# A change to a kernel

A Trainium2 kernel in raw Bass. Each change is traced through the code before it is run; then its result is given, and at the end why.

## The inputs

The reference program's inputs, by name, type and shape:

~~~text
L0_attn_x: float32 [32, 256, 128]
L0_attn_W_in: float32 [512, 128]
L0_attn_conv_w: float32 [256, 1, 4]
L0_attn_conv_b: float32 [256]
L0_attn_W_x: float32 [288, 256]
L0_attn_W_dt: float32 [256, 256]
L0_attn_b_dt: float32 [256]
L0_attn_A_log: float32 [256, 16]
L0_attn_D: float32 [256]
L0_attn_W_out: float32 [128, 256]
L0_ffn_w_gate: float32 [128, 8]
L0_ffn_w1: float32 [8, 128, 256]
L0_ffn_w3: float32 [8, 128, 256]
L0_ffn_w2: float32 [8, 256, 128]
~~~

## The kernel

This version passes the check below. Parts that the changes do not touch are left out, as marked.

~~~python
import concourse.bass as bass
from concourse import mybir
from contextlib import ExitStack
F32 = mybir.dt.float32
F32R = mybir.dt.float32r
I32 = mybir.dt.int32
U32 = mybir.dt.uint32
ALU = mybir.AluOpType
ACT = mybir.ActivationFunctionType
AX_X = mybir.AxisListType.X
P = 128
BATCH, SEQ, D = 32, 256, 128
TOKENS = BATCH * SEQ
TILES = TOKENS // P
GROUP = 512
# ... lines 16 to 19 left out
HALVES = INNER // P
# ... lines 21 to 24 left out
FULL = PAIRS // SLOTS - 1
MIXED = EXPERTS // 2
MOE_TILES = FULL + MIXED + 1
HALF = MOE_TILES - 1
# ... lines 29 to 38 left out
STEPS_A = 12
EXP_CAP = 40.0
SLOT3 = 3
REGION = TOKENS + SLOTS
CHUNKS = ((0, 1), (1, 3))
CHOICES = ((0, 1), (1, 2), (3, 1))
ROWS_V = (13,)
ROWS_P = (1, 3, 5, 6, 9, 11, 14)
ROWS_A = tuple(g for g in range(GROUPS) if g not in ROWS_V + ROWS_P)
BLOCK = 2 * GT
BLOCKS = TILES // BLOCK
STORED = (STEPS_A - 2) // 2
SUMS = ((6, 7), (0, 1, 2, 3, 4, 5))
EARLY = (6, 7)
# ... lines 53 to 59 stand in the diff
    yt_dram = nc.dram_tensor("moe_out", (PAIRS, D), F32, kind="Internal").ap()
    ctx = ExitStack()
    with ctx:
        def sb(name, shape, dt=F32):
            return ctx.enter_context(nc.sbuf_tensor(name, shape, dt))
        def pb(name):
            return ctx.enter_context(nc.psum_tensor(name, [P, 2 * GROUP], F32))
        def sem(name):
            return ctx.enter_context(nc.semaphore(name))
        xacc = sb("xacc", [P, TILES, D])
        xnT = sb("xnT", [P, TOKENS])
        xn = sb("xn", [P, TILES * ROW])
# ... lines 72 to 78 stand in the diff
        bdt = sb("bdt", [P, HALVES])
        dsk = sb("dsk", [P, HALVES])
        dsk8 = sb("dsk8", [P, HALVES])
        wg = sb("wg", [P, EXPERTS])
        ident = sb("ident", [P, P])
        slot_u = sb("slot_u", [P, TOP_K, TILES], U32)
        eid_i = sb("eid_i", [P, ENTRIES], I32)
        src_i = sb("src_i", [P, ENTRIES], I32)
        dst_u = sb("dst_u", [P, MOE_TILES, GT], U32)
# ... lines 88 to 94 left out
        part = sb("part", [P, GT, TOP_K])
        slot_p = sb("slot_p", [P, 2, GT])
        acc = sb("acc", [P, HALVES, GROUP])
        xc = sb("xc", [P, SLOT3, HALVES, GROUP])
        sz = sb("sz", [P, SLOT3, HALVES, GROUP])
        ebuf = sb("ebuf", [P, HALVES, GROUP])
        th = sb("th", [P, HALVES, GROUP])
        al = sb("al", [P, HALVES, GROUP])
        gbuf = sb("gbuf", [P, HALVES, GROUP])
# ... lines 104 to 110 stand in the diff
        wlox = sb("wlox", [P, 2 * HID], F32R)
        xhi = sb("xhi", [P, 2, SLOTS], F32R)
        xlo = sb("xlo", [P, 2, SLOTS], F32R)
        def in_xn(at, n):
            return xn[:, at:at + n]
        spent = OUTS * GROUP
        w13 = [xnT[:, spent + 512 * b:spent + 512 * (b + 1)] for b in range(2)]
        w2b = [xnT[:, spent + 1024 + 256 * b:spent + 1024 + 256 * (b + 1)] for b in range(2)]
        xs = [in_xn(1536 + GT * ROW * b, GT * ROW).rearrange("p (j r) -> p j r", j=GT) for b in range(2)]
# ... lines 120 to 154 left out
        mv = flat(gbuf[:, :, :])[:, 128:256].rearrange("p (q j s) -> p q j s", q=QUARTERS, s=2)
        var = flat(gbuf[:, :, :])[:, 256:320].rearrange("p (q j) -> p q j", q=QUARTERS)
        rst = flat(gbuf[:, :, :])[:, 320:384].rearrange("p (q j) -> p q j", q=QUARTERS)
        lnv = flat(gbuf[:, :, :])[:, 384:448].rearrange("p (q j) -> p q j", q=QUARTERS)
        nrt = flat(gbuf[:, :, :])[:, 448:448 + QT]
        rstd = sb("rstd", [P, QUARTERS, QT])
        shift = sb("shift", [P, QUARTERS, QT])
        def je(t):
# ... lines 163 to 169 stand in the diff
        inc = je(sz[:, 2, 1, :])
        m1 = gbuf[:, 1, 0:64]
        m2 = gbuf[:, 1, 64:128]
        c1 = gbuf[:, 1, 128:192]
        dlt = gbuf[:, 1, 320:384]
        den = gbuf[:, 1, 384:448]
        cmp_m = flat(xc[:, 2, :, :])[:, 0:EXPERTS * STEPS_T].rearrange("p (e m) -> p e m", e=EXPERTS)
        cmp_t = flat(xc[:, 2, :, :])[:, 256:256 + ENTRIES * BINS].rearrange("p (t e) -> p t e", e=BINS)
        cmp_s = flat(y2[:, :, :])[:, 0:ENTRIES * BINS].rearrange("p (t e) -> p t e", e=BINS)
        tail = flat(xc[:, 2, :, :])[:, 896:896 + ENTRIES]
        at_t = flat(xc[:, 2, :, :])[:, 936:936 + ENTRIES]
        odd = flat(xc[:, 2, :, :])[:, 976:976 + ENTRIES]
        PA, PB, PC, PD = pb("PA"), pb("PB"), pb("PC"), pb("PD")
# ... lines 183 to 188 left out
        s_cst = sem("s_cst")
# ... lines 190 to 209 left out
        s_slot = sem("s_slot")
# ... lines 211 to 218 left out
        s_cv = sem("s_cv")
        s_xc = sem("s_xc")
        s_sz = sem("s_sz")
        s_u = sem("s_u")
        s_g = sem("s_g")
        s_abs = sem("s_abs")
        s_exp = sem("s_exp")
        s_ln = sem("s_ln")
# ... lines 227 to 233 stand in the diff
        s_add = sem("s_add")
        s_w13 = [sem(f"s_w13_{b}") for b in range(2)]
        s_w2 = [sem(f"s_w2_{b}") for b in range(2)]
        s_xs = [sem(f"s_xs_{b}") for b in range(2)]
        s_ys = [sem(f"s_ys_{b}") for b in range(OUTS)]
        s_w13x = [sem(f"s_w13x_{m}") for m in range(MIXED)]
        s_w2x = [sem(f"s_w2x_{m}") for m in range(MIXED)]
        s_whi = sem("s_whi")
# ... lines 242 to 252 left out
        s_yc = sem("s_yc")
# ... lines 254 to 266 left out
        def mixer(eng, step, first, last):
            def whole(g):
                step(g, g % SLOT3, g + 1 < GROUPS, 0 <= g < GROUPS, 1 <= g <= GROUPS, g >= 2)
# ... lines 270 to 272 left out
            turns = max(min(last, GROUPS - 1) - start, 0) // SLOT3
            if turns:
                with eng.Fori(0, turns) as i:
                    for k in range(SLOT3):
                        step(i * SLOT3 + (start + k), (start + k) % SLOT3, True, True, True, True)
            for g in range(start + turns * SLOT3, last):
# ... lines 279 to 287 left out
        def choices(n):
            return sum(q0 < CHUNKS[n][0] + CHUNKS[n][1] for q0, _ in CHOICES)
        def rows_at(t, n):
            if isinstance(t, int):
                return sum(32 if FULL <= u < HALF else 16 for u in range(t % 2, t + 1, 2))
            return n * 16 + 16
        def slots(t):
            return SUB if isinstance(t, int) and t == HALF else SLOTS
# ... lines 296 to 298 left out
        def is_mixed(t):
            return isinstance(t, int) and FULL <= t < HALF
        @block.sync
        def _(sp):
# ... lines 303 to 320 left out
            def entry(table, t, last):
                at = slice(t, t + 1) if isinstance(t, int) else bass.ds(t, 1)
# ... lines 323 to 367 left out
            for e in range(EXPERTS):
                row = entry(pad_i, e, EXPERTS * REGION - SLOTS)
                sp.dma_start(xs_dram[bass.ds(row, SLOTS), :].rearrange("(j p) d -> p j d", p=P),
                             zrow[:, :, :].broadcast_to([P, GT, ROW])).then_inc(s_fill, 16)
# ... lines 372 to 406 left out
            held = {t + 2: load_up_last(t + 2, t % 2)}
            load_down(t + 1, (t + 1) % 2)
            for t in range(t + 2, MOE_TILES):
                if t + 1 < MOE_TILES:
                    held[t + 1] = load_up_last(t + 1, (t + 1) % 2)
                load_down_last(t, t % 2, held[t])
# ... lines 413 to 416 left out
                sp.dma_start(out_t[:, at], xacc[:, at]).then_inc(s_store, 16)
            last = ((TILES - BLOCK, GT), (TILES - GT, 2), (TILES - 2, 2))
            sp.wait_ge(s_got[BLOCKS - 1], 16 * TOP_K)
            for n, (j, jn) in enumerate(last):
                sp.wait_ge(s_add, GROUPS + n)
                sp.dma_start(out_t[:, j:j + jn], xacc[:, j:j + jn]).then_inc(s_store, 16)
            sp.wait_ge(s_store, 16 * (len(STORES) + len(last)))
        @block.gpsimd
# ... lines 425 to 430 stand in the diff
            gp.iota(iot[:, 0:STEPS_T], [[SUB, STEPS_T]], base=0, channel_multiplier=0).then_inc(s_cst, 1)
            gp.iota(iot[:, 128:128 + EXPERTS], [[-1, EXPERTS]], base=EXPERTS, channel_multiplier=0).then_inc(s_cst, 1)
            gp.iota(iot[:, 256:256 + FULL], [[2, FULL]], base=0, channel_multiplier=0).then_inc(s_cst, 1)
            gp.iota(iot[:, 256 + FULL:256 + ENTRIES], [[1, 2 * MIXED + 1]], base=0, channel_multiplier=0).then_inc(s_cst, 1)
            gp.iota(iot[:, 320:320 + EXPERTS], [[REGION, EXPERTS]], base=0, channel_multiplier=0).then_inc(s_cst, 1)
            gp.iota(iot[:, 136:136 + STORED * BLOCK], [[TOP_K * P * BLOCK, STORED], [P, BLOCK]], base=0,
                    channel_multiplier=1).then_inc(s_cst, 1)
# ... lines 438 to 444 stand in the diff
                             base=0, pattern=[[-1, P]], channel_multiplier=1).then_inc(s_cst, 1)
            gp.tensor_copy(thr, iot[:, 0:STEPS_T]).then_inc(s_con, 1)
            gp.memset(first[:, BINS:BINS + 1], 0.0).then_inc(s_con, 1)
            gp.tensor_copy(rev, iot[:, 128:128 + EXPERTS]).then_inc(s_con, 1)
            gp.tensor_copy(tix, iot[:, 256:256 + ENTRIES]).then_inc(s_con, 1)
            gp.tensor_copy(reg0, iot[:, 320:320 + EXPERTS]).then_inc(s_con, 1)
            gp.tensor_copy(xn_row[:, :, HOME], iot[:, 136:136 + TILES]).then_inc(s_con, 1)
            gp.memset(zrow[:, :, :], 0.0).then_inc(s_con, 1)
# ... lines 453 to 468 left out
            def follow(i):
                if 21 <= i < 32:
                    gp.wait_ge(s_dve, TABLES_AT - 2 + 2 * (i - 21))
                elif 32 <= i < 34:
                    gp.wait_ge(s_cv, 3)
                elif i == 34:
                    gp.wait_ge(s_cv, 4)
                elif i == 35:
                    gp.wait_ge(s_taps, 2)
                elif 36 <= i < 38:
                    gp.wait_ge(s_dt, 1)
                elif i == 38:
                    gp.wait_ge(s_cv, 5)
                elif i >= 39:
                    gp.wait_ge(s_ch, min(1 + (i - 39) * CHAIN // 9, (STEPS_A - 2) * CHAIN))
            for n, (q0, qn) in enumerate(CHUNKS):
                gp.wait_ge(s_slot, n + 1)
# ... lines 486 to 495 left out
            for t in range(MOE_TILES):
                gp.wait_ge(s_dst, t + 1)
                gp.wait_ge(s_yc, t + 1)
                for j in range(slots(t) // P):
                    if j == 1:
                        gp.wait_ge(s_h1, min(t + 3, MOE_TILES))
                    elif j == 2:
                        gp.wait_ge(s_h3, min(t + 3, MOE_TILES))
                    elif j == 3:
                        gp.wait_ge(s_T, min(t + 4, MOE_TILES))
                    gp.indirect_dma_start(yt_dram, bass.IndirectOffsetOnAxis(ap=dst_u[:, t, j:j + 1], axis=0),
                                          yo[t % OUTS][:, j, :], None, bounds_check=PAIRS - 1, oob_is_err=False).then_inc(s_ys[t % OUTS], 16)
            for b in range(OUTS):
                gp.wait_ge(s_ys[b], 16 * sum(slots(t) // P for t in range(b, MOE_TILES, OUTS)))
            gp.wait_ge(s_base, 16 * STORED)
            for some in SUMS:
                for c in range(TOP_K):
                    for k in some:
                        if c:
                            gp.wait_ge(s_got[k], 16)
                        elif k >= STORED and k not in EARLY:
# ... lines 517 to 523 left out
        def _(pe):
            def setup(r):
                if r == 0:
                    pe.wait_ge(s_wld, 16 * 10)
                    for a in range(4):
                        pe.transpose(PB[:, a * P:(a + 1) * P], win_raw[:, a, :], ident[:, :])
                    for kb in range(2):
                        for ob in range(2):
                            at = 512 + kb * 256 + ob * 128
                            last = pe.transpose(PB[:, at:at + P], wdt_raw[:, ob, kb * P:(kb + 1) * P], ident[:, :])
                elif r == 3:
                    pe.wait_ge(s_wcp, 2)
                    pe.wait_ge(s_tapw, TAPS)
                    for k in range(TAPS):
                        last = pe.transpose(PB[:, k * P:(k + 1) * P], tap_raw[:, k, :], ident[:, :])
                elif r == 1:
                    pe.wait_ge(s_wcp, 3)
                    for ib in range(2):
                        pe.transpose(PB[:, ib * P:(ib + 1) * P], wo_raw[:, ib * P:(ib + 1) * P], ident[:, :])
                    for n, rows in enumerate((wxB, wxC)):
                        for ib in range(2):
                            at = 512 + (n * 2 + ib) * P
                            last = pe.matmul(PB[:, at:at + P], rows[:, ib * P:(ib + 1) * P], inv16, start=True, stop=True)
                else:
                    pe.wait_ge(s_wcp, 5)
                    for ib in range(2):
                        for kb in range(2):
# ... lines 551 to 557 stand in the diff
                q = g * GT // QT
                if q >= 2:
                    pe.wait_ge(s_lcp, q - 1)
                for j in range(GT * g, GT * g + GT):
                    at = logits_at(q) + (j - q * QT) * EXPERTS
                    last = pe.matmul(PC[:, at:at + P], xnT[:, j * P:(j + 1) * P],
                                     wg[:, :].unsqueeze(1).broadcast_to([P, P // EXPERTS, EXPERTS]),
                                     start=True, stop=True)
                last.then_inc(s_lg, 1)
            def ranks(n):
                q0, qn = CHUNKS[n]
                pe.wait_ge(s_msk, choices(n))
                m = msk[:, q0 * QT:(q0 + qn) * QT, :].rearrange("p j e -> p (j e)")
                at, to = q0 * QT * EXPERTS, (q0 + qn) * QT * EXPERTS
                pe.matmul(PD[:, at:to], tri, m, start=True, stop=True).then_inc(s_rk, 1)
                pe.matmul(PD[:, 512 + at:512 + to], ones_pp, m, start=True, stop=True).then_inc(s_rk, 1)
# ... lines 574 to 587 stand in the diff
                if b:
                    pe.wait_ge(s_sz, g + 1)
                else:
                    pe.wait_ge(s_add, g - 1)
                for j in range(GT):
                    for k in range(HALVES):
                        last = pe.matmul(PB[:, j * D:(j + 1) * D], y2[:, k, j * P:(j + 1) * P], WoT[:, k, :],
                                         start=(k == 0), stop=(k == 1))
                last.then_inc(s_out, 1)
            def project(g, slot, b):
                static = isinstance(g, int)
                pe.wait_ge(s_xc, g + 1)
                if not (static and g < 1):
# ... lines 601 to 603 left out
                for c_ in range(HALVES):
                    for k in range(HALVES):
                        last = pe.matmul(PC[:, c_ * GROUP:(c_ + 1) * GROUP], Wc[:, k, c_ * P:(c_ + 1) * P],
                                         xc[:, slot, k, :], start=(k == 0), stop=(k == 1))
                last.then_inc(s_u, 1)
            def source(g, at=0, n=GROUP):
                return xnT[:, bass.ds(g * GROUP + (GROUP + at), n)] if not isinstance(g, int) else \
# ... lines 611 to 618 left out
            def gated(g):
                for c_ in range(HALVES):
                    last = pe.matmul(PB[:, c_ * GROUP:(c_ + 1) * GROUP],
                                     WinT[:, INNER + c_ * P:INNER + (c_ + 1) * P], source(g), start=True, stop=True)
                last.then_inc(s_z, 1)
            def mix(g, slot, a, b, c, d):
                static = isinstance(g, int)
                if a and not (static and g == STEPS_A):
                    if not (static and g + 1 < 1):
                        pe.wait_ge(s_taps, g + 1)
# ... lines 629 to 636 stand in the diff
                    if not (static and g + 1 < 1):
                        pe.wait_ge(s_sz, g + 1)
                    if d:
# ... lines 640 to 647 stand in the diff
                    pe.wait_ge(s_xnp, ROWS_P.index(g) + 1)
                elif g in ROWS_V:
                    pe.wait_ge(s_xn, ROWS_V.index(g) + 1)
                else:
                    pe.wait_ge(s_xna, ROWS_A.index(g) + 1)
                if g >= 2:
                    pe.wait_ge(s_xnT, g - 1)
                for j in range(GT):
                    t = g * GT + j
                    at = (g % 2) * 512 + j * P
                    last = pe.transpose(PA[:, at:at + P], xn_row[:, t, 0:D], ident[:, :])
# ... lines 659 to 685 left out
            mixer(pe, mix, 0, STEPS_A)
            def transp(t, n, b, first):
# ... lines 688 to 691 left out
                for j in range(slots(t) // P):
                    last = pe.transpose(PD[:, j * P:(j + 1) * P], xs[b][:, j, 0:D], ident[:, :])
                last.then_inc(s_T, 1)
            def up(t, b, first):
                pe.wait_ge(s_wlo, t + 1)
                pe.wait_ge(s_xhi, t + 1)
                for m, (ps, free, done) in enumerate(((PA, s_sil, s_h1), (PB, s_hid, s_h3))):
                    if not first:
                        pe.wait_ge(free, t)
                    elif m == 0:
                        pe.wait_ge(s_taps, STEPS_A + 1)
                    else:
                        pe.wait_ge(s_sz, STEPS_A + 1)
                        pe.wait_ge(s_add, STEPS_A - 1)
# ... lines 706 to 714 left out
            def up_halves(t, b):
# ... lines 716 to 718 left out
                for m, (ps, free, done) in enumerate(((PA, s_sil, s_h1), (PB, s_hid, s_h3))):
# ... lines 720 to 733 left out
            def down(t, n, b, first):
# ... lines 735 to 737 left out
                    pe.wait_ge(s_w2x[t - FULL], 16)
                pe.wait_ge(s_w2[b], n * 16 + 16)
                if not first:
                    pe.wait_ge(s_yc, t)
                for j in range(slots(t) // P):
                    for k in range(HALVES):
                        last = pe.matmul(PD[:, 512 + j * D:512 + (j + 1) * D],
                                         hid[b][:, k * SLOTS + j * P:k * SLOTS + (j + 1) * P],
# ... lines 746 to 752 stand in the diff
            up(1, 1, False)
            transp(2, 1, 0, False)
            down(0, 0, 0, True)
            with pe.Fori(0, (FULL - 4) // 2) as i:
                up(i * 2 + 2, 0, False)
                transp(i * 2 + 3, i + 1, 1, False)
                down(i * 2 + 1, i, 1, False)
                up(i * 2 + 3, 1, False)
                transp(i * 2 + 4, i + 2, 0, False)
                down(i * 2 + 2, i + 1, 0, False)
            for t in range(2 + (FULL - 4) // 2 * 2, MOE_TILES):
# ... lines 764 to 766 left out
                    up_halves(t, t % 2)
                if t + 1 < MOE_TILES:
                    transp(t + 1, (t + 1) // 2, (t + 1) % 2, False)
                down(t - 1, (t - 1) // 2, (t - 1) % 2, False)
            pe.wait_ge(s_sil, MOE_TILES)
            convolved(STEPS_A)
            t = MOE_TILES - 1
            down(t, t // 2, t % 2, False)
# ... lines 775 to 783 stand in the diff
                pe.wait_ge(s_y2, GROUPS + h)
                for j in range(2 * h, 2 * h + 2):
                    at = h * GROUP + j * D
                    for k in range(HALVES):
                        last = pe.matmul(PB[:, at:at + D], y2[:, k, j * P:(j + 1) * P], WoT[:, k, :],
                                         start=(k == 0), stop=(k == 1))
                last.then_inc(s_out, 1)
        @block.scalar
        def _(act):
            act.preload_act_table_set("natural_log_exp_and_others")
            def setup(r):
                act.wait_ge(s_wtp, (0, 3, 1, 2).index(r) + 1)
                if r == 0:
                    act.activation(WinT[:, :], PB[:, 0:512], ACT.Copy).then_inc(s_wcp, 1)
                    act.activation(wdtT, PB[:, 512:1024].rearrange("p (a b) -> p a b", a=2), ACT.Copy).then_inc(s_wcp, 1)
                elif r == 3:
                    act.activation(Wtap[:, :, :], PB[:, 0:512].rearrange("p (a b) -> p a b", a=TAPS),
                                   ACT.Copy).then_inc(s_wcp, 1)
# ... lines 802 to 808 stand in the diff
                                   ACT.Copy).then_inc(s_wcp, 1)
                    act.activation(dsk8[:, :], dsk[:, :], ACT.Copy, scale=-8.0).then_inc(s_wcp, 1)
                    act.activation(nbdt[:, :], bdt[:, :], ACT.Copy, scale=-1.0).then_inc(s_wcp, 1)
                    act.activation(bdt05[:, :], bdt[:, :], ACT.Copy, scale=0.05).then_inc(s_wcp, 1)
            def softmax_exp(n):
                q0, qn = CHUNKS[n]
                J = slice(q0 * QT, (q0 + qn) * QT)
                act.wait_ge(s_dlt, choices(n))
                act.activation(den[:, J], dlt[:, J], ACT.Exp).then_inc(s_edl, 1)
            def normalise(g):
                q = g * GT // QT
                act.wait_ge(s_shift, q + 1)
                for t in range(g * GT, (g + 1) * GT):
                    at = slice(t - q * QT, t - q * QT + 1)
                    last = act.activation(xn_row[:, t, 0:D], xacc[:, t, :], ACT.Identity,
                                          bias=shift[:, q, at], scale=rstd[:, q, at])
                last.then_inc(s_xna, 1)
            def root(q):
# ... lines 827 to 829 left out
                act.activation(rst[:, q], lnv[:, q], ACT.Exp, scale=-0.5).then_inc(s_std, 1)
            def take(g):
                act.wait_ge(s_xt, g + 1)
                act.activation(xnT[:, g * GROUP:(g + 1) * GROUP], PA[:, (g % 2) * 512:(g % 2) * 512 + 512],
                               ACT.Copy).then_inc(s_xnT, 1)
# ... lines 835 to 866 left out
            act.activation(acc[:, 1, :], PA[:, GROUP:2 * GROUP], ACT.Identity, bias=cb[:, 1:2], scale=cw[:, 1, TAPS - 1:TAPS])
            act.wait_ge(s_xp, 1)
            act.activation(acc[:, 0, SEQ:GROUP], PA[:, SEQ:GROUP], ACT.Identity,
                           bias=cb[:, 0:1], scale=cw[:, 0, TAPS - 1:TAPS]).then_inc(s_tap0, 1)
# ... lines 871 to 875 left out
            act.activation(xc[:, 0, 0, 0:SEQ], PA[:, 0:SEQ], ACT.Silu, bias=cb[:, 0:1])
            act.activation(xc[:, 0].rearrange("p a b -> p (a b)")[:, SEQ:2 * GROUP], flat(acc[:, :, :])[:, SEQ:2 * GROUP],
                           ACT.Silu).then_inc(s_xc, 1)
            act.wait_ge(s_z, 1)
            act.activation(sz[:, 0].rearrange("p a b -> p (a b)"), PB[:, :], ACT.Silu).then_inc(s_sz, 1)
            def mix(g, slot, a, b, c, d, held=False):
                static = isinstance(g, int)
                nxt = (slot + 1) % SLOT3
                def conv():
                    act.wait_ge(s_xr, g + 2)
                    if not (static and g + 1 < 1):
                        act.wait_ge(s_xc, g + 1)
                    act.activation(acc[:, 1, :], PA[:, GROUP:2 * GROUP], ACT.Identity,
                                   bias=cb[:, 1:2], scale=cw[:, 1, TAPS - 1:TAPS])
                    act.wait_ge(s_xp, g + 2)
                    if not (static and g < 2):
                        act.wait_ge(s_ch, g * CHAIN - CHAIN)
                    act.activation(xc[:, nxt, 0, 0:SEQ], PA[:, 0:SEQ], ACT.Silu, bias=cb[:, 0:1])
                    act.activation(acc[:, 0, SEQ:GROUP], PA[:, SEQ:GROUP], ACT.Identity,
                                   bias=cb[:, 0:1], scale=cw[:, 0, TAPS - 1:TAPS]).then_inc(s_tap0, 1)
                def decay():
                    act.wait_ge(s_dt, g)
                    if not (static and g < 2):
                        act.wait_ge(s_ch, g * CHAIN - 2 * CHAIN + 1)
                    for c_ in range(HALVES):
                        last = act.activation(th[:, c_, :], ebuf[:, c_, :], ACT.Tanh, scale=0.05,
# ... lines 902 to 904 left out
                    if not (static and g < 2):
                        act.wait_ge(s_ch, g * CHAIN - 2 * CHAIN + 5)
                    act.activation(al[:, :, :], th[:, :, :], ACT.Copy, bias=0.5, scale=0.5).then_inc(s_al, 1)
                if c and static and g == STEPS_A:
# ... lines 909 to 911 left out
                if c and not (static and g == STEPS_A):
                    decay()
                if b:
                    act.preload_act_table_set("natural_log_exp_and_others")
                    act.wait_ge(s_u, g + 1)
                    if not (static and g < 1):
                        act.wait_ge(s_th, g)
                    for c_ in range(HALVES):
                        last = act.activation(ebuf[:, c_, :], PC[:, c_ * GROUP:(c_ + 1) * GROUP], ACT.Abs,
                                              bias=bdt[:, c_:c_ + 1])
                    last.then_inc(s_abs, 1)
                    act.wait_ge(s_abs, g + 1)
                    act.activation(ebuf[:, :, :], ebuf[:, :, :], ACT.Exp, scale=-1.0).then_inc(s_exp, 1)
                    act.wait_ge(s_exp, g + 1)
                    act.activation(ebuf[:, :, :], ebuf[:, :, :], ACT.Ln, bias=1.0).then_inc(s_ln, 1)
                    act.preload_act_table_set("silu_and_others")
# ... lines 928 to 941 stand in the diff
            def round_w(t, n, b, first):
                act.wait_ge(s_w13[b], n * 32 + 32)
                if not first:
                    act.wait_ge(s_h3, t - 1)
                act.activation(whi[:, b, :], w13[b], ACT.Copy).then_inc(s_whi, 1)
            def round_mixed(t, b):
                m = t - FULL
                act.wait_ge(s_w13x[m], 32)
                if m:
                    act.wait_ge(s_h3, t)
                act.activation(whix[:, :], w13x[m], ACT.Copy).then_inc(s_whix, 1)
# ... lines 953 to 963 left out
            def round_x(t, b):
                act.wait_ge(s_T, t + 1)
                act.activation(xhi[:, b, 0:slots(t)], PD[:, 0:slots(t)], ACT.Copy).then_inc(s_xhi, 1)
# ... lines 967 to 971 left out
            def tile_step(t, n, b, more):
# ... lines 973 to 975 left out
                if more and isinstance(t, int) and is_mixed(t + 1):
# ... lines 977 to 979 left out
            held = STEPS_A - 1
            mix(held, held % SLOT3, True, True, True, True, True)
            round_w(0, 0, 0, True)
            round_x(0, 0)
            act.wait_ge(s_z, held + 2)
            act.activation(sz[:, STEPS_A % SLOT3].rearrange("p a b -> p (a b)"), PB[:, :], ACT.Silu).then_inc(s_sz, 1)
            round_w(1, 0, 1, True)
            act.wait_ge(s_taps, held + 2)
            act.activation(xc[:, STEPS_A % SLOT3].rearrange("p a b -> p (a b)")[:, SEQ:2 * GROUP], flat(acc[:, :, :])[:, SEQ:2 * GROUP],
# ... lines 989 to 1006 left out
            for t in range(opening + 2 * turns, MOE_TILES):
                tile_step(t, t // 2, t % 2, t + 1 < MOE_TILES)
            mixer(act, mix, STEPS_A, GROUPS + 2)
        @block.vector
        def _(ve):
# ... lines 1012 to 1017 left out
            def spread(q, j0, j1):
                if j0 == 0:
                    ve.wait_ge(s_x[q] if q else s_x0, 16)
                for j in range(j0, j1):
                    if q == 0 and j == QT // 2:
                        ve.wait_ge(s_x[q], 16)
                    last = ve.bn_stats(st[:, j, :], xacc[:, q * QT + j, :])
                link(last)
# ... lines 1026 to 1038 left out
            def scale(g):
# ... lines 1040 to 1046 left out
            def pick(logit, best, oh, t_, c_, shape):
                rev_b = rev.unsqueeze(1).broadcast_to(shape)
                link(ve.reduce_max(best, logit, AX_X))
                link(ve.tensor_tensor(t_, logit, best.unsqueeze(2).broadcast_to(shape), ALU.is_equal))
                link(ve.tensor_tensor(t_, t_, rev_b, ALU.mult))
                link(ve.reduce_max(c_, t_, AX_X))
                link(ve.tensor_tensor(oh, rev_b, c_.unsqueeze(2).broadcast_to(shape), ALU.is_equal))
            def take_logits(q):
                ve.wait_ge(s_lg, (q + 1) * QT // GT)
                at, Q = logits_at(q), slice(q * QT, (q + 1) * QT)
                ve.tensor_copy(L[:, Q, :], je(PC[:, at:at + QT * EXPERTS])).then_inc(s_lcp, 1)
            def chunk(n):
                q0, qn = CHUNKS[n]
                return q0 * QT, qn * QT, slice(q0 * QT, (q0 + qn) * QT)
            def choose(n):
# ... lines 1062 to 1065 left out
                pick(L[:, J, :], m1[:, J], oh1[:, J, :], tmp[:, J, :], xn_row[:, J, OWN], shape)
                link(ve.scalar_tensor_tensor(L2[:, J, :], oh1[:, J, :], -3.0e38, L[:, J, :], ALU.mult, ALU.add))
                pick(L2[:, J, :], m2[:, J], oh2[:, J, :], tmp[:, J, :], xn_row[:, J, OWN + 1], shape)
                ve.tensor_tensor(msk[:, J, :], oh1[:, J, :], oh2[:, J, :], ALU.add).then_inc(s_msk, 1)
                ve.tensor_tensor(dlt[:, J], m2[:, J], m1[:, J], ALU.subtract).then_inc(s_dlt, 1)
            def place(n):
# ... lines 1072 to 1074 left out
                link(ve.tensor_copy(tot[:, J, :], je(PD[:, 512:1024])[:, J, :]))
# ... lines 1076 to 1080 left out
                link(ve.tensor_tensor(tmp[:, J, :], tmp[:, J, :], je(PD[:, 0:512])[:, J, :], ALU.add))
                link(ve.tensor_tensor(tmp[:, J, :], tmp[:, J, :], reg0.unsqueeze(1).broadcast_to(shape), ALU.add))
                for k, oh in enumerate((oh1, oh2)):
                    link(ve.tensor_tensor(L2[:, J, :], oh[:, J, :], tmp[:, J, :], ALU.mult))
                    link(ve.reduce_sum(sf[:, k, J], L2[:, J, :], AX_X))
                ve.wait_ge(s_edl, n + 1)
                link(ve.tensor_scalar(c1[:, J], den[:, J], 1.0, None, ALU.add))
                link(ve.reciprocal(xn_row[:, J, SHARE], c1[:, J]))
                link(ve.tensor_tensor(xn_row[:, J, SHARE + 1], xn_row[:, J, SHARE], den[:, J], ALU.mult))
# ... lines 1090 to 1096 stand in the diff
                    ve.wait_ge(s_ch, g * CHAIN - CHAIN + n)
                if part == 0:
                    ve.wait_ge(s_th, g)
                    step(ve.scalar_tensor_tensor(gbuf[:, :, :], th[:, :, :], -1.0, xc[:, prv], ALU.add, ALU.mult))
                    ve.wait_ge(s_al, g)
                    step(ve.tensor_scalar(al[:, :, :], al[:, :, :], 0.01, 0.99, ALU.max, ALU.min))
# ... lines 1103 to 1109 stand in the diff
                    after(4)
                    for c_ in range(HALVES):
                        last = ve.tensor_tensor_scan(hbuf[:, c_, :], al[:, c_, :], gbuf[:, c_, :], 0.0, ALU.mult, ALU.add)
                    step(last)
                elif part == 3:
                    after(5)
                    step(ve.scalar_tensor_tensor(hbuf[:, :, :], gates[:, 1:2, :].broadcast_to([P, HALVES, GROUP]), 1.0,
                                                 hbuf[:, :, :], ALU.add, ALU.mult))
                else:
                    after(6)
                    for c_ in range(HALVES):
                        last = ve.scalar_tensor_tensor(hbuf[:, c_, :], xc[:, prv, c_, :], dsk8[:, c_:c_ + 1],
# ... lines 1122 to 1125 left out
                    if part == 4:
                        ve.tensor_tensor(y2[:, :, :], hbuf[:, :, :], sz[:, prv], ALU.mult).then_inc(s_y2, 1)
                    else:
                        for h in range(2):
                            at = slice(h * SEQ, (h + 1) * SEQ)
                            ve.tensor_tensor(y2[:, :, at], hbuf[:, :, at], sz[:, prv, :, at], ALU.mult).then_inc(s_y2, 1)
            def softplus(g):
                ve.wait_ge(s_ln, g + 1)
                for c_ in range(HALVES):
# ... lines 1135 to 1140 stand in the diff
                        ve.wait_ge(s_tap0, g + 2)
                    else:
                        ve.wait_ge(s_cv, g * 2 + j + 1)
                own = slice(1 - c_, SPG)
                a_v = acc[:, c_, :].rearrange("p (s l) -> p s l", s=SPG)[:, own, j:SEQ]
                p_v = PA[:, c_ * GROUP:(c_ + 1) * GROUP].rearrange("p (s l) -> p s l", s=SPG)[:, own]
                ins = ve.scalar_tensor_tensor(a_v, p_v[:, :, 0:SEQ - j], cw[:, c_, TAPS - 1 - j:TAPS - j],
                                              a_v, ALU.mult, ALU.add)
                if c_ == HALVES - 1:
                    ins.then_inc(s_taps if j == TAPS - 1 else s_cv, 1)
            def add_out(g):
                static = isinstance(g, int)
                ve.wait_ge(s_out, g)
                if static and (g - 2) // 2 in EARLY:
                    ve.wait_ge(s_got[(g - 2) // 2], 16 * TOP_K)
                at = bass.ds(g * GT - 2 * GT, GT) if not static else slice((g - 2) * GT, (g - 1) * GT)
                ve.tensor_tensor(xacc[:, at, :], PB[:, 0:GROUP].rearrange("p (j d) -> p j d", j=GT),
                                 xacc[:, at, :], ALU.add).then_inc(s_add, 1)
            def mix(g, slot, a, b, c, d):
# ... lines 1160 to 1166 left out
                if a:
                    tap(g, 2, 0)
                    tap(g, 2, 1)
                if c:
                    chain(g, slot, 1)
                if a:
                    tap(g, 3, 0)
                    tap(g, 3, 1)
# ... lines 1175 to 1180 stand in the diff
            def mix_before_experts(g, slot, a, b, c, d):
                tap(g, 1, 0)
                tap(g, 1, 1)
                add_out(g)
                chain(g, slot, 0)
                for j in (2, 3):
# ... lines 1187 to 1192 stand in the diff
            factors(0)
            spread(1, 0, QT)
            variance(1)
            spread(2, 0, H)
            factors(1)
            spread(2, H, QT)
            variance(2)
            spread(3, 0, QT)
# ... lines 1201 to 1209 left out
            scale(13)
# ... lines 1211 to 1219 left out
            link(ve.tensor_tensor(cmp_m, thr.unsqueeze(1).broadcast_to(em), cnt.unsqueeze(2).broadcast_to(em), ALU.is_lt))
# ... lines 1221 to 1235 left out
            link(ve.tensor_tensor(cmp_t, cum.unsqueeze(1).broadcast_to(te), at_t.unsqueeze(2).broadcast_to(te),
                                  ALU.is_le))
            ve.reduce_sum(eid_f, cmp_t, AX_X)
            link(ve.tensor_tensor(cmp_s, cmp_t, skip.unsqueeze(1).broadcast_to(te), ALU.mult))
# ... lines 1240 to 1255 left out
            ve.wait_ge(s_slot, len(CHUNKS))
            ve.wait_ge(s_eid, 1)
            mixer(ve, mix, 1, STEPS_A - 1)
            mixer(ve, mix_before_experts, STEPS_A - 1, STEPS_A)
            def low(t, b, first):
# ... lines 1261 to 1263 left out
                ve.tensor_tensor(xlo[:, b, 0:slots(t)], PD[:, 0:slots(t)], xhi[:, b, 0:slots(t)].bitcast(F32), ALU.subtract).then_inc(s_xlo, 1)
            def glu(t, b, first):
# ... lines 1266 to 1269 left out
                ve.tensor_tensor(halves(hid[b], t), halves(sil, t), halves(PB[:, :], t), ALU.mult).then_inc(s_hid, 1)
# ... lines 1271 to 1275 left out
            def tile_at(t):
                return slice(t, t + 1) if isinstance(t, int) else bass.ds(t, 1)
# ... lines 1278 to 1282 left out
            def match(t, n, b, first):
# ... lines 1284 to 1287 left out
                if is_mixed(t):
                    at = FULL + 2 * (t - FULL)
                    for h in range(2):
                        J = slice(h * (GT // 2), (h + 1) * (GT // 2))
                        last = ve.tensor_tensor(mine[:, J, :], xs[b][:, J, OWN:OWN + TOP_K],
                                                tile_r[:, at + h:at + h + 1].unsqueeze(2).broadcast_to([P, GT // 2, TOP_K]),
# ... lines 1294 to 1298 left out
                ve.tensor_tensor(mine[:, 0:n, :], xs[b][:, 0:n, OWN:OWN + TOP_K],
                                 tile_r[:, at].unsqueeze(2).broadcast_to([P, n, TOP_K]),
# ... lines 1301 to 1310 left out
            def sum_p(t, b, first):
                ve.wait_ge(s_part, t + 1)
                if not first:
                    ve.wait_ge(s_yc, t - 1)
                n = slots(t) // P
                ve.reduce_sum(slot_p[:, b, 0:n], part[:, 0:n, :], AX_X).then_inc(s_ps, 1)
            def scale_y(t, b, ring, used):
# ... lines 1318 to 1322 left out
                ve.tensor_tensor(yo[ring][:, 0:n, :], PD[:, 512:512 + n * D].rearrange("p (j d) -> p j d", j=n),
                                 slot_p[:, b, 0:n].unsqueeze(2).broadcast_to([P, n, D]), ALU.mult).then_inc(s_yc, 1)
            def tile_step_v(t, n, b, ring, used, early=False, last=False):
# ... lines 1326 to 1328 left out
                if not last:
                    match(t + 1, n + b, 1 - b, False)
                    low(t + 1, 1 - b, early and t == 0)
                    if isinstance(t, int) and is_mixed(t + 1):
# ... lines 1333 to 1338 left out
            def static_step_v(t):
                u = t - 1
                tile_step_v(t, t // 2, t % 2, u % OUTS, u // OUTS if u >= OUTS else None, t < 2, t == MOE_TILES - 1)
# ... lines 1342 to 1345 left out
            held = STEPS_A - 1
            low(0, 0, True)
            chain(held, held % SLOT3, 1)
            for t in range(2):
                static_step_v(t)
                chain(held, held % SLOT3, 2 + t)
            static_step_v(2)
            chain(held, held % SLOT3, 4)
            opening = 2 * OUTS - 2
            turns = (MOE_TILES - 1 - opening) // OUTS
# ... lines 1356 to 1362 left out
            for t in range(opening + turns * OUTS, MOE_TILES):
                static_step_v(t)
            g = STEPS_A
            slot = g % SLOT3
            chain(g, slot, 0)
            tap(g, 1, 0)
            tap(g, 1, 1)
            t = MOE_TILES - 1
            scale_y(t, t % 2, t % OUTS, t // OUTS)
            add_out(g)
            tap(g, 2, 0)
            tap(g, 2, 1)
            chain(g, slot, 1)
            tap(g, 3, 0)
# ... lines 1377 to 1382 stand in the diff
                mix(g, g % SLOT3, True, True, True, True)
            g = GROUPS - 2
            slot = g % SLOT3
            tap(g, 1, 0)
            tap(g, 1, 1)
            add_out(g)
            chain(g, slot, 0)
            tap(g, 2, 0)
            tap(g, 2, 1)
            chain(g, slot, 1)
            tap(g, 3, 0)
            tap(g, 3, 1)
# ... lines 1395 to 1400 stand in the diff
            for part_ in range(3):
                chain(g, slot, part_)
# ... lines 1403 to 1408 stand in the diff
            for part_ in range(3):
                chain(g, slot, part_)
            add_out(g)
            chain(g, slot, 3)
            chain(g, slot, 5)
            for h in range(2):
                ve.wait_ge(s_out, GROUPS + 1 + h)
                ve.wait_ge(s_got[BLOCKS - 1], 16 * TOP_K)
                at = slice(TILES - GT + 2 * h, TILES - GT + 2 * h + 2)
                ve.tensor_tensor(xacc[:, at, :], PB[:, h * (GROUP + 2 * D):h * (GROUP + 2 * D) + 2 * D].rearrange("p (j d) -> p j d", j=2),
# ... lines 1419 to 1440 left out
~~~

## The check

Each version is built for the chip and then run in the instruction-level simulator with its race detector on. The run must end, and the outputs must be finite and agree with the reference within bounds. A version can fail by a data race, a semaphore race, a deadlock, NaN or inf, wrong values, a read of memory that it has not written, or a refusal by the build. The simulator fills memory that was never written with NaN and refuses most reads of bytes that still belong to an earlier tile. The race detector takes semaphore waits and drains, with what follows from them, as order. Queue order serves between TensorE's matmuls and transposes, except in the row-tile case below; on another engine it does not order a compute instruction's write after an earlier compute instruction's read, whatever the distance. It also counts as data races, when nothing orders them, two engines on one PSUM bank and 32-partition quadrant, reads included; two matmuls from different row tiles of one tiling mode into one bank and quadrant; and two Pool instructions in which different Q7 cores both read or both write the same 16 partitions, the cores being counted from each operand's start partition. A wait on an engine's compute instruction covers its earlier compute instructions. Most reads of SBUF or PSUM bytes last written under another tensor's name are refused, padding included.

## Change 1, to the kernel above

~~~diff
--- before.py
+++ after.py
@@ -53,7 +53,10 @@
 STORES = (5, 6)
 OUTS = 8
 CHAIN = 7
+B_USED, C_USED = 4, 6
 TABLES_AT = 78
+STRIP = 32
+STRIPS = P // STRIP
 def block_kernel(nc, x, W_in, conv_w, conv_b, W_x, W_dt, b_dt, A_log, D_skip, W_out,
                  w_gate, w1, w3, w2, out):
     xs_dram = nc.dram_tensor("moe_in", (EXPERTS * REGION, ROW), F32, kind="Internal").ap()
@@ -72,7 +75,7 @@
         xn_row = xn[:, :].rearrange("p (t r) -> p t r", r=ROW)
         WinT = sb("WinT", [P, 2 * INNER])
         Wc = sb("Wc", [P, HALVES, INNER])
-        WgB = sb("WgB", [P, 4, P])
+        WgS = sb("WgS", [P, HALVES, STRIP])
         WoT = sb("WoT", [P, HALVES, D])
         cw = sb("cw", [P, HALVES, TAPS])
         cb = sb("cb", [P, HALVES])
@@ -104,7 +107,9 @@
         hbuf = sb("hbuf", [P, HALVES, GROUP])
         Wtap = sb("Wtap", [P, TAPS, P])
         y2 = sb("y2", [P, HALVES, GROUP])
-        thg = sb("thg", [P, SLOT3, 2, GROUP])
+        held_g = sb("held_g", [P, 2, GROUP])
+        lgt = sb("lgt", [P, P])
+        tg = sb("tg", [P, STRIPS, 2])
         whi = sb("whi", [P, 2, 2 * HID], F32R)
         wlo = sb("wlo", [P, 2, 2 * HID], F32R)
         whix = sb("whix", [P, 2 * HID], F32R)
@@ -163,7 +168,7 @@
             return t.rearrange("p (j e) -> p j e", e=EXPERTS)
         L = je(hbuf[:, 0, :])
         L2 = je(hbuf[:, 1, :])
-        oh1, oh2 = je(thg[:, 2, 0, :]), je(thg[:, 2, 1, :])
+        oh1, oh2 = je(held_g[:, 0, :]), je(held_g[:, 1, :])
         msk = je(y2[:, 0, :])
         tmp = je(y2[:, 1, :])
         tot = je(sz[:, 2, 0, :])
@@ -227,7 +232,10 @@
         s_dt = sem("s_dt")
         s_th = sem("s_th")
         s_al = sem("s_al")
-        s_thg = sem("s_thg")
+        s_lt = sem("s_lt")
+        s_tg = sem("s_tg")
+        s_gb = sem("s_gb")
+        s_hold = sem("s_hold")
         s_ch = sem("s_ch")
         s_y2 = sem("s_y2")
         s_out = sem("s_out")
@@ -425,6 +433,7 @@
         def _(gp):
             gp.memset(ident[:, :], 0.0).then_inc(s_cst, 1)
             gp.memset(tri, 0.0).then_inc(s_cst, 1)
+            gp.memset(WgS[:, :, :], 0.0).then_inc(s_cst, 1)
             gp.memset(ones_pp, 1.0).then_inc(s_cst, 1)
             gp.memset(inv16, 1.0 / STATE).then_inc(s_cst, 1)
             gp.memset(ones64, 1.0).then_inc(s_cst, 1)
@@ -438,7 +447,7 @@
             gp.iota(iot[:, 136 + STORED * BLOCK:136 + TILES], [[TOP_K * P * BLOCK, BLOCKS - STORED], [1, BLOCK]],
                     base=STORED * TOP_K * P * BLOCK, channel_multiplier=BLOCK).then_inc(s_cst, 1)
             gp.iota(iot[:, 200:201], [[0, 1]], base=PAIRS, channel_multiplier=1).then_inc(s_cst, 1)
-            gp.wait_ge(s_cst, 13)
+            gp.wait_ge(s_cst, 14)
             gp.affine_select(out=ident[:, :], in_=ident[:, :], compare_op=ALU.not_equal, fill=1.0,
                              base=0, pattern=[[-1, P]], channel_multiplier=1).then_inc(s_cst, 1)
             gp.affine_select(out=tri, in_=tri, compare_op=ALU.is_ge, fill=1.0,
@@ -551,7 +560,7 @@
                             last = pe.matmul(PB[:, ib * 256:(ib + 1) * 256], wx_raw[:, kb, ib * P:(ib + 1) * P],
                                              wdtT[:, kb, :], start=(kb == 0), stop=(kb == 1))
                 last.then_inc(s_wtp, 1)
-            pe.wait_ge(s_cst, 15)
+            pe.wait_ge(s_cst, 16)
             pe.wait_ge(s_wg, 16)
             def logits(g):
                 pe.wait_ge(s_xnT, g + 1)
@@ -574,14 +583,25 @@
             def gates(g, slot, b):
                 static = isinstance(g, int)
                 if not (static and g < 1):
-                    pe.wait_ge(s_thg, g)
+                    pe.wait_ge(s_ch, g * CHAIN - CHAIN + B_USED)
+                    if static and g == STEPS_A - 1:
+                        pe.wait_ge(s_hold, 1)
                 else:
                     pe.wait_ge(s_slot, len(CHUNKS))
+                for k in range(HALVES):
+                    for j in range(STRIPS):
+                        last = pe.matmul(PD[j * STRIP:(j + 1) * STRIP, 0:P], WgS[:, k, :],
+                                         xc[:, slot, k, j * P:(j + 1) * P], start=(k == 0), stop=(k == 1))
+                last.then_inc(s_g, 1)
+            def spread(g):
+                pe.wait_ge(s_tg, g)
+                if not (isinstance(g, int) and g < 2):
+                    pe.wait_ge(s_ch, g * CHAIN - 2 * CHAIN + C_USED)
                 for n in range(2):
-                    for k in range(HALVES):
-                        last = pe.matmul(PD[:, n * GROUP:(n + 1) * GROUP], WgB[:, n * 2 + k, :],
-                                         xc[:, slot, k, :], start=(k == 0), stop=(k == 1))
-                last.then_inc(s_g, 1)
+                    rows_n = PD[:, n * GROUP:(n + 1) * GROUP].rearrange("p (j b c) -> p b j c", j=STRIPS, b=STRIPS)
+                    for b in range(STRIPS):
+                        last = pe.transpose(rows_n[:, b], tg[:, b, n:n + 1].broadcast_to([P, P]), ident[:, :])
+                last.then_inc(s_gb, 1)
             def out(g, slot, b):
                 static = isinstance(g, int)
                 pe.wait_ge(s_y2, g - 1)
@@ -629,8 +649,13 @@
                     if static and g == 0:
                         pe.wait_ge(s_xc, 1)
                     convolved(g)
+                if c and not (static and g == STEPS_A):
+                    spread(g)
                 if d:
                     out(g, slot, b)
+                if c and static and g == STEPS_A:
+                    pe.wait_ge(s_yc, MOE_TILES)
+                    spread(g)
                 if b:
                     project(g, slot, b)
                 if a:
@@ -640,8 +665,6 @@
                         pe.wait_ge(s_add, g)
                     gated(g)
                 if b:
-                    if static and g == STEPS_A:
-                        pe.wait_ge(s_yc, MOE_TILES)
                     gates(g, slot, b)
             def rows(g, between=None):
                 if g in ROWS_P:
@@ -746,7 +769,8 @@
                                          (w2x[t - FULL] if mixed and j >= GT // 2 else w2b[b])[:, k * D:(k + 1) * D],
                                          start=(k == 0), stop=(k == 1))
                 last.then_inc(s_y, 1)
-            pe.wait_ge(s_thg, STEPS_A)
+            pe.wait_ge(s_lt, STEPS_A)
+            pe.wait_ge(s_hold, 1)
             transp(0, 0, 0, True)
             up(0, 0, True)
             transp(1, 0, 1, False)
@@ -775,9 +799,11 @@
             pe.wait_ge(s_hid, MOE_TILES)
             mixer(pe, mix, STEPS_A, GROUPS - 1)
             g = GROUPS - 1
+            spread(g)
             project(g, g % SLOT3, True)
             out(g, g % SLOT3, True)
             gates(g, g % SLOT3, True)
+            spread(g + 1)
             out(g + 1, (g + 1) % SLOT3, False)
             pe.wait_ge(s_add, GROUPS)
             for h in range(2):
@@ -802,7 +828,7 @@
                 elif r == 1:
                     act.activation(WoT[:, :, :], PB[:, 0:256].rearrange("p (a b) -> p a b", a=2), ACT.Copy,
                                    scale=-0.125).then_inc(s_wcp, 1)
-                    act.activation(WgB[:, :, :], PB[:, 512:1024].rearrange("p (a b) -> p a b", a=4),
+                    act.activation(WgS[:, :, 0:2], PB[:, 512:1024].rearrange("p (n k b) -> p k n b", n=2, k=HALVES)[:, :, :, 0],
                                    ACT.Copy).then_inc(s_wcp, 1)
                 else:
                     act.activation(Wc[:, :, :], PB[:, 0:512].rearrange("p (a b) -> p a b", a=2),
@@ -928,14 +954,19 @@
                 if a and not held:
                     act.wait_ge(s_z, g + 2)
                     act.activation(sz[:, nxt].rearrange("p a b -> p (a b)"), PB[:, :], ACT.Silu).then_inc(s_sz, 1)
-                if b:
-                    act.wait_ge(s_g, g + 1)
-                    act.activation(thg[:, slot].rearrange("p a b -> p (a b)"), PD[:, :], ACT.Tanh,
-                                   scale=0.5).then_inc(s_thg, 1)
                 if a and not held:
                     act.wait_ge(s_taps, g + 2)
                     act.activation(xc[:, nxt].rearrange("p a b -> p (a b)")[:, SEQ:2 * GROUP], flat(acc[:, :, :])[:, SEQ:2 * GROUP],
                                    ACT.Silu).then_inc(s_xc, 1)
+                if b:
+                    if held:
+                        act.wait_ge(s_gb, g)
+                        act.activation(held_g[:, :, :], PD[:, :].rearrange("p (n l) -> p n l", n=2), ACT.Copy).then_inc(s_hold, 1)
+                    act.wait_ge(s_lt, g + 1)
+                    if not (static and g < 1):
+                        act.wait_ge(s_gb, g)
+                    act.activation(tg[:, :, :], lgt[:, :].rearrange("p (b n) -> p b n", b=STRIPS)[:, :, 0:2], ACT.Tanh,
+                                   scale=0.5).then_inc(s_tg, 1)
             mixer(act, mix, 0, 1)
             act.wait_ge(s_tab, 1)
             mixer(act, mix, 1, STEPS_A - 1)
@@ -1090,7 +1121,8 @@
                 ve.tensor_copy(slot_u[:, :, J], sf[:, :, J]).then_inc(s_slot, 1)
             def chain(g, slot, part):
                 prv = (slot + 2) % SLOT3
-                gates = thg[:, prv]
+                kept = isinstance(g, int) and g == STEPS_A - 1
+                gates = held_g if kept else PD[:, :].rearrange("p (n l) -> p n l", n=2)
                 def step(ins):
                     ins.then_inc(s_ch, 1)
                 def after(n):
@@ -1103,7 +1135,10 @@
                 elif part == 1:
                     after(2)
                     step(ve.memset(al[:, :, :].rearrange("p a (s l) -> p a s l", s=SPG)[:, :, :, 0], 0.0))
-                    ve.wait_ge(s_thg, g)
+                    if kept:
+                        ve.wait_ge(s_hold, 1)
+                    else:
+                        ve.wait_ge(s_gb, g)
                     step(ve.scalar_tensor_tensor(gbuf[:, :, :], gates[:, 0:1, :].broadcast_to([P, HALVES, GROUP]), 1.0,
                                                  gbuf[:, :, :], ALU.add, ALU.mult))
                 elif part == 2:
@@ -1135,6 +1170,11 @@
                     last = ve.scalar_tensor_tensor(ebuf[:, c_, :], PC[:, c_ * GROUP:(c_ + 1) * GROUP],
                                                    nbdt[:, c_:c_ + 1], ebuf[:, c_, :], ALU.max, ALU.add)
                 last.then_inc(s_dt, 1)
+            def turn(g):
+                ve.wait_ge(s_g, g + 1)
+                if not (isinstance(g, int) and g < 1):
+                    ve.wait_ge(s_tg, g)
+                ve.transpose(lgt[:, :], PD[:, 0:P]).then_inc(s_lt, 1)
             def tap(g, j, c_):
                 if c_ == 0:
                     if j == 1:
@@ -1175,6 +1215,9 @@
                 if c:
                     chain(g, slot, 2)
                     chain(g, slot, 3)
+                if b:
+                    turn(g)
+                if c:
                     chain(g, slot, 4)
                 if b:
                     softplus(g)
@@ -1187,6 +1230,7 @@
                     tap(g, j, 0)
                     tap(g, j, 1)
                 softplus(g)
+                turn(g)
             H = QT // 2
             spread(0, 0, QT)
             variance(0)
@@ -1377,6 +1421,7 @@
             tap(g, 3, 1)
             chain(g, slot, 2)
             chain(g, slot, 3)
+            turn(g)
             chain(g, slot, 4)
             softplus(g)
             for g in range(STEPS_A + 1, GROUPS - 2):
@@ -1395,6 +1440,7 @@
             chain(g, slot, 2)
             softplus(g)
             chain(g, slot, 3)
+            turn(g)
             chain(g, slot, 4)
             g = GROUPS - 1
             slot = g % SLOT3
@@ -1403,6 +1449,7 @@
             softplus(g)
             chain(g, slot, 3)
             add_out(g)
+            turn(g)
             chain(g, slot, 4)
             g = GROUPS
             slot = g % SLOT3
~~~

### Trace

1. Hunks in order.
- Constants: `B_USED, C_USED = 4, 6`, `STRIP = 32`, `STRIPS = 4`.
- `WgB` [P,4,P] becomes `WgS` [P,2,32].
- `thg` [P,3,2,512] is replaced by `held_g` [P,2,512], `lgt` [P,128] and `tg` [P,4,2]; `oh1`/`oh2` move onto `held_g`.
- Semaphore `s_thg` goes; `s_lt`, `s_tg`, `s_gb`, `s_hold` come.
- Pool: one more memset (`WgS`); `s_cst` waits 13→14 and, on TensorE, 15→16.
- TensorE: `gates` writes PD bank 0, columns 0:128, in four column tiles; the new `spread` writes PD banks 0 and 1; `mix`, the pre-expert waits and the tail are reordered.
- ScalarE: fills `WgS[:, :, 0:2]`; tanh now goes `lgt`→`tg`; at the held step PD is copied to `held_g`.
- VectorE: `chain` reads the gates from PD or `held_g`; the new `turn` transposes PD[:, 0:128] to `lgt`; turns are placed in `mix`, `mix_before_experts` and the static tail.

2. `s_cst` count. The memsets are ident, tri, WgS, ones_pp, inv16, ones64: 6. The iotas are the five table ones, the two at 136, and the one at 200: 8. That gives 14, then two affine selects give 16. The waits shown agree. Any other reader of `s_cst` is in omitted lines.

3. Is `WgS` filled before use? Pool zeroes [P,2,32]. TensorE waits `s_cst` 16, and ScalarE writes columns 0:2 after a `s_wtp` wait, so the zeroing comes first provided the setup calls, whose lines are omitted, follow that wait. The source `"p (n k b) -> p k n b"` with index 0 picks column 512+(n*2+k)*128, which matches `at = 512 + (n * 2 + ib) * P`. All 128 columns there hold the same mean because `inv16` is constant. Shapes are [P,2,2] on both sides.

4. Do the indices survive the round trip? `gates` puts logit n of token j*128+c at partition 32j+n, column c. The VectorE transpose works in 32×32 blocks, as the Trainium skill's VectorE page says, so `lgt[32j+r, 32b+n]` holds token j*128+32b+r. `tg[:, b, n]` takes column 32b+n. `spread` writes `tg[p,b,n]`, p=32j+c, to column j*128+b*32+c of bank n. Token order is restored and every partition receives the row.

5. Does the accumulation flag order hurt? The loop is k outside, j inside; each j has its own quadrant, and the Trainium skill's PSUM page makes the clear per bank and quadrant. Each quadrant gets start at k=0 and accumulates at k=1. The four matmuls are column tiles with K=128, not different row tiles.

6. `s_ch` numbering. `after(n)` waits `g * CHAIN - CHAIN + n`, so chain(g) starts from 7(g-1). Part 0 steps twice (the `th` product, the `al` clamp); part 1 steps twice (memset, B multiply); part 2 once (scan); part 3 once (C use); part 4 follows `after(6)`. So B is consumed at +4 and C at +6, which agrees with `B_USED` and `C_USED`.

7. Is a middle trip, g=5, ordered? TensorE `spread(5)` waits `s_tg` 5 and `s_ch` 25-7+... ; the value is 35-14+6=27, chain(4)'s C use (base 21, +6). VectorE chain(5) part 1 waits `s_gb` 5. `gates(5)` waits 35-7+4=32, the B use of chain(5), and writes bank 0 only, while C in bank 1 is still wanted. VectorE `turn(5)` comes after chain part 3 and waits `s_g` 6; part 1 (count 32) is behind it already. ScalarE waits `s_lt` 6 and `s_gb` 5, then writes `tg`. The dependency runs forward with no loop.

8. The first trip: `gates(0)` waits `s_slot` 2; `turn(0)` needs `s_g` 1; `spread(1)` needs `s_tg` 1 and skips the `s_ch` wait. The call that carries VectorE's group 0 is in omitted lines.

9. The held step, g = STEPS_A-1 = 11. Here VectorE does not run `mix` but `mix_before_experts`. The code is `tap(g, 1, …)`, `add_out(g)`, `chain(g, slot, 0)`, taps 2 and 3, `softplus(g)`, `turn(g)`. Chain(11) part 1 is not in it. It comes later: `low(0, 0, True)` and then `chain(held, held % SLOT3, 1)`. What is `s_ch` at that time? Chain(10) ends at 70; chain(11) part 0 lifts it to 72.

10. What does TensorE need for `gates(11)`? The lines are:
`pe.wait_ge(s_ch, g * CHAIN - CHAIN + B_USED)`
`if static and g == STEPS_A - 1:` `pe.wait_ge(s_hold, 1)`.
The hold wait is added to the `s_ch` wait and does not replace it. For g=11 the first value is 77-7+4 = 74. That count is reached only by the B multiply in chain(11) part 1.

11. Can VectorE reach part 1 before `gates(11)`? `turn(11)` opens with `ve.wait_ge(s_g, g + 1)`, that is `s_g` ≥ 12. The only increment of `s_g` printed is `last.then_inc(s_g, 1)` in `gates`, once per group; the twelfth is `gates(11)`'s. VectorE runs its queue in order, so part 1 stands behind the turn. TensorE stays at `s_ch` 74 with the value at 72; VectorE stays at `s_g` 12 with the value at 11. This is a cycle.

12. Could g=11 fall inside TensorE's `Fori`, where `static` is false? Then the hold test drops out but the `s_ch` wait remains, with the same 74. The cycle holds in either form. Nothing else prints an increment of `s_ch`: only `step` in `chain` does.

13. There is a second edge of the same cycle: even without the turn, `low(0, 0, True)` subtracts with `xhi`, whose producer `round_x(0, 0)` waits `s_T` 1 from `transp(0, …)`, which TensorE issues after `mixer(pe, mix, 0, STEPS_A)` and so after `gates(11)`. Part 1 is behind that too.

14. Does ScalarE break it? At the held step it waits `s_gb` 11, copies PD into `held_g`, raises `s_hold`, then waits `s_lt` 12 from `turn(11)`. `s_hold` does arrive, and satisfies TensorE's second wait, but not the first. ScalarE then joins the blocked engines.

15. Remaining places. `spread(12)` waits `s_yc` MOE_TILES, `s_tg` 12 and `s_ch` 84-14+6=76, chain(11)'s C use, done between the expert tiles. `transp(0)` behind `s_lt` 12 and `s_hold` 1 is protected in PD. At the tail, `gates(15)` waits 14*7+4=102; VectorE does chain(15) parts 0 to 3 before `turn(15)`, so no loop there. `held_g` as `oh1`/`oh2` was read before `s_slot`, long before the ScalarE copy. SBUF shrinks: 12288+2048 bytes leave, 256+4096+512+32 enter.

16. Forecast. The data path, indices and PSUM bank use look consistent, and ordinary steps are ordered. The held step is not: `gates(11)` needs `s_ch` 74 from chain(11) part 1, which VectorE puts behind `turn(11)`, which needs `gates(11)`. This holds on every schedule and no earlier certain fault was found, so the run is expected to hang at group 11, before the expert tiles.

Verdict before the run: it deadlocks (chance of passing: 3 in 100).

### Result

The version deadlocked.

~~~text
DeadlockException: Deadlock detected!
simulate(): machine quiescent with 5 timeline(s) still parked — deadlock:
  Core 0: DVE waits for PE, PE waits for DVE.
  The program has branches, so an instruction said to be still to come may never run.
  Core 0: DVE is stuck at I-4735 (EventSemaphore, just before kernel.py:1177): s_g (Sem143) is 11 and must be >= 12. PE I-2544 (Matmult, kernel.py:593) would add 1, but comes 8 instructions after I-2536, where PE is stuck; 4 more instructions would add to it.
  Core 0: PE is stuck at I-2536 (EventSemaphore, just before kernel.py:593): s_ch (Sem154) is 72 and must be >= 74. DVE I-4749 (Memset, kernel.py:1137) would add 1, but comes 8 instructions after I-4735, where DVE is stuck; 39 more instructions would add to it.
  Core 0: SP is stuck at I-264 (EventSemaphore, just before kernel.py:337): s_whi (Sem180) is 0 and must be >= 1. ACT I-3619 (Activation, kernel.py:977) would add 1, but comes 2 instructions after I-3616, where ACT is stuck; 19 more instructions would add to it.
  Core 0: ACT is stuck at I-3616 (EventSemaphore, just before kernel.py:968): s_lt (Sem150) is 11 and must be >= 12. DVE I-4736 (StreamTranspose, kernel.py:1177) would add 1, but comes 1 instruction after I-4735, where DVE is stuck; 4 more instructions would add to it.
  Core 0: PL is stuck at I-1348 (EventSemaphore, just before kernel.py:515): s_dst (Sem196) is 0 and must be >= 1. DVE I-4741 (TensorScalarPtr, kernel.py:1353) would add 1, but comes 4 instructions after I-4735, where DVE is stuck; 27 more instructions would add to it.
~~~

## Trying a fix

Steps 10 and 11 found it: PE holds at `s_ch` 72 of 74, DVE at `s_g` 11 of 12. For group 11, `held_g` already replaces PD, so `gates` must wait for `s_hold` instead of `B_USED`; moving the turn would still leave step 13's edge.

~~~diff
--- before.py
+++ after.py
@@ -584,7 +584,8 @@
                 static = isinstance(g, int)
                 if not (static and g < 1):
-                    pe.wait_ge(s_ch, g * CHAIN - CHAIN + B_USED)
                     if static and g == STEPS_A - 1:
                         pe.wait_ge(s_hold, 1)
+                    else:
+                        pe.wait_ge(s_ch, g * CHAIN - CHAIN + B_USED)
                 else:
                     pe.wait_ge(s_slot, len(CHUNKS))
~~~

`s_hold` follows the ScalarE copy of both PD banks, which follows `spread(11)`; that one already waited for `s_ch` 69, the last gate read of chain(10). So `gates(11)` may overwrite PD, and chain(11) reads `held_g`. The copy needs only `s_gb` 11 and `project(11)`, both earlier on TensorE. The counts in the tail look consistent. The remaining risk is a race or a left-out wait in the expert or tail section, never reached so far. Chance of passing: 82 in 100.

The patched version passed the check.

The run confirms that the hang is gone and shows no second fault; the patched version was not run on a chip. The patch cures the fault: group 11 waits for the copy, other groups keep `B_USED`, and nothing of the change is given up. "The copy needs only `s_gb` 11 and `project(11)`" is too narrow: ScalarE's queue first passes `act.wait_ge(s_dt, g)`, which VectorE raises. Step 13's edge rests on left-out waits of `low`.

## Why change 1 failed

The rule comes from the code: an engine may not wait for a count that another engine can produce only after the waiting instruction has run.

In the earlier kernel `gates` waited `s_thg`, raised by ScalarE's tanh into `thg`, so freeing PD did not wait for the B multiply that uses those gates.

A chip would very likely hang too (not run): the Trainium skill lists unsatisfiable semaphore waits as a cause of hangs.

The trace in hindsight. The forecast of the trace was right. Steps 9 to 11 decided it.

One slip: step 7 writes "25-7+..." for the `spread(5)` wait. The term is 35-14+6 = 27, which the same sentence then gives. The other counts hold on recounting: 14 and 16 for `s_cst`, 32, 76 and 102.

Step 8 rests on an omitted call for VectorE's group 0, and step 3 on omitted setup calls. Step 13 rests on the omitted waits of `low`. Step 12 leaves the loop bounds open. The hang does not depend on them, but the repair does: its `s_hold` branch acts only where `g` is static, so the pass of the patched version implies that TensorE's group 11 lies outside the `Fori`.

The result confirms step 14: ScalarE stands at its wait for `turn(11)`, past the `s_hold` copy.

To carry over. When a producer's wait on a consumer's running count is kept beside a special wait for one peeled iteration, recompute that count with the peeled iteration's own instruction order on the consuming engine.
